# A change to a kernel

A Trainium2 kernel in raw Bass. Each change is traced through the code before it is run; then its result is given, and at the end why.

## The inputs

From the reference program:

~~~python
kernel_name = 'mk_gnn_preln_d2_gnn_r64_dba9a5'
~~~

The reference program's inputs, by name, type and shape:

~~~text
x: float32 [100000, 16]
src: int32 [50000]
dst: int32 [50000]
edge_attr_16: float32 [50000, 16]
edge_attr_8: float32 [50000, 8]
L0_gnn_W1: float32 [8, 64]
L0_gnn_b1: float32 [64]
L0_gnn_W2: float32 [64, 256]
L0_gnn_b2: float32 [256]
L0_gnn_root: float32 [16, 16]
L0_gnn_bias: float32 [16]
L0_gnn_ln_w: float32 [16]
L0_gnn_ln_b: float32 [16]
L1_gnn_W_msg: float32 [16, 256]
L1_gnn_b_msg: float32 [256]
L1_gnn_W_attn: float32 [16, 256]
L1_gnn_b_attn: float32 [256]
~~~

## The kernel

This version passes the check below. Parts that the changes do not touch are left out, as marked.

~~~python
from contextlib import ExitStack
import concourse.bass as bass
from concourse import mybir
F32 = mybir.dt.float32
I32 = mybir.dt.int32
BF16 = mybir.dt.bfloat16
ALU = mybir.AluOpType
ACT = mybir.ActivationFunctionType
X = mybir.AxisListType.X
N = 100000
E = 50000
C = 16
P = 125
T = E // P
CT = 8
CE = CT * P
NCH = T // CT
NP = N // P
NS = NP // NCH
W = C * C
HID = 64
K8 = 8
ENDS = 2 * T
EP = 100
EG = ENDS // EP
SPLITC = E // 8 // (NCH // 2)
NB = 10
NN = NP // NB
EPS = 1e-5
SKIP = float(1 << 20)
BIG = 3.0e38
LINKS1 = 20
STEPS = NCH * 4
class Chain:
    def __init__(self, sem):
        self.sem, self.count, self.loop = sem, 0, None
    def next(self):
        self.count += 1
        return self.now()
    def now(self):
        if self.loop is None:
            return self.count
        i, first, per = self.loop
        return i * per + (self.count - first * per)
    def enter(self, i, first, per):
        self.loop = (i, first, per)
        self.start = self.count
    def leave(self, times):
        per = self.loop[2]
        assert self.count - self.start == per, (self.count, self.start, per)
        self.count = self.start + times * per
        self.loop = None
def gnn_kernel(nc, x, src_cols, dst, dst_cols, ends, end_cols, ea16T, ea8T, W1, b1, W2, b2, root, bias, ln_w, ln_b,
               Wm, bm, Wa, ba, ident, fold, out, part=2):
    agg_tab = nc.dram_tensor("agg_tab", [N, C + 1], F32, kind="Internal").ap()
    ft_tab = nc.dram_tensor("ft_tab", [N, C], F32, kind="Internal").ap()
    x1_tab = nc.dram_tensor("x1_tab", [N, C], F32, kind="Internal").ap()
    stack_tab = nc.dram_tensor("stack_tab", [6 * C, E], BF16, kind="Internal").ap()
    flag_tab = nc.dram_tensor("flag_tab", [E], F32, kind="Internal").ap()
    row_tab = nc.dram_tensor("row_tab", [4, T, 2, W], F32, kind="Internal").ap()
    with ExitStack() as ctx:
        def sb(name, shape, dt=F32):
            return ctx.enter_context(nc.sbuf_tensor(name, shape, dt))
        def sem(name):
            return ctx.enter_context(nc.semaphore(name))
        def sem2(name):
            return [sem(f"{name}_even"), sem(f"{name}_odd")]
# ... lines 68 to 89 left out
        ARENA = 27400
        arena = sb("arena", [128, ARENA])
        place = [0]
        def carve(rows, cols, dt=F32):
            words = cols if dt != BF16 else cols // 2
            a = arena[0:rows, place[0]:place[0] + words]
            place[0] += words
            assert place[0] <= ARENA, place[0]
            return a if dt == F32 else a.bitcast(dt)
# ... lines 99 to 134 left out
        assert place[0] <= base
        place[0] = top0
        zero = carve(P, NP * (C + 1) // 8)
        place[0] = base
        ag = [carve(P, NN * (C + 1)).rearrange("p (n c) -> p n c", n=NN) for _ in range(2)]
        xn = [carve(P, NN * C).rearrange("p (n c) -> p n c", n=NN) for _ in range(2)]
        nt = [carve(P, NN * C).rearrange("p (n c) -> p n c", n=NN) for _ in range(3)]
        nq = carve(P, NN * C).rearrange("p (n c) -> p n c", n=NN)
        ns = [carve(P, NN * C) for _ in range(2)]
        nst = carve(P, 6 * NN).rearrange("p (k n) -> p k n", k=6)
        place[0] = 0
        src1 = [carve(P, CT, I32) for _ in range(2)]
        rows1 = [carve(P, CT * C).rearrange("p (t c) -> p t c", c=C) for _ in range(2)]
        h1 = [carve(P, CT * C).rearrange("p (t c) -> p t c", c=C) for _ in range(2)]
        sq1 = carve(P, CT * C).rearrange("p (t c) -> p t c", c=C)
        st1 = carve(P, 5 * CT).rearrange("p (k t) -> p k t", k=5)
        stk = [carve(6 * C + 3, CE, BF16) for _ in range(2)]
        flg = [carve(128, CE) for _ in range(2)]
        dsb = [carve(P, CE, I32) for _ in range(2)]
        dc1 = [carve(P, 2 * CT).rearrange("p (k t) -> p k t", k=2) for _ in range(2)]
        sc1 = [carve(P, CT, I32) for _ in range(2)]
        base1 = place[0]
        Sm = [carve(P, CT * P).rearrange("p (t e) -> p t e", t=CT) for _ in range(2)]
        Lm = [carve(P, CT * P).rearrange("p (t e) -> p t e", t=CT) for _ in range(2)]
        En = [carve(P, 4 * W).rearrange("p (t m w) -> p t m w", t=2, m=2) for _ in range(8)]
        Mx = [carve(128, 4 * P).rearrange("p (h e) -> p h e", h=2) for _ in range(2)]
        MT = [carve(P, 2 * W).rearrange("p (t w) -> p t w", t=2) for _ in range(2)]
        dd = [carve(P, 2 * W).rearrange("p (t w) -> p t w", t=2) for _ in range(2)]
        ex = [carve(P, 2 * W).rearrange("p (t w) -> p t w", t=2) for _ in range(2)]
        lnd = [carve(P, 2 * W).rearrange("p (t w) -> p t w", t=2) for _ in range(2)]
        Rd = [carve(P, 2 * W).rearrange("p (t w) -> p t w", t=2) for _ in range(2)]
        at = carve(P, 2 * W).rearrange("p (t w) -> p t w", t=2)
        wv = [carve(P, 2 * W).rearrange("p (t w) -> p t w", t=2) for _ in range(2)]
        arow = [carve(2, 2 * W) for _ in range(2)]
        vr = [carve(P, 2 * C).rearrange("p (t c) -> p t c", t=2) for _ in range(2)]
        fts = [carve(P, CT * C).rearrange("p (t c) -> p t c", t=CT) for _ in range(2)]
        top1, place[0] = place[0] - 2 * CT * C, base1
        rows4 = [carve(EP, EG * W).rearrange("p (g w) -> p g w", g=EG) for _ in range(4)]
        bound1 = carve(128, 6 * ENDS).rearrange("p (m h e) -> p m h e", m=3, h=2)
        bm_r = carve(128, 2 * ENDS).rearrange("p (h e) -> p h e", h=2)
        bm_nf, bm_sf = (carve(128, ENDS) for _ in range(2))
        end_ft = carve(EP, EG * C).rearrange("p (g c) -> p g c", g=EG)
        end_x1 = carve(EP, EG * C).rearrange("p (g c) -> p g c", g=EG)
        fin = [carve(P, NN * C) for _ in range(3)]
        assert place[0] <= top1, (place[0], top1)
        place[0] = base1
        bm_m, bm_x, bm_c, bm_w, bm_a = (carve(128, 2 * ENDS).rearrange("p (h e) -> p h e", h=2) for _ in range(5))
        assert place[0] <= base1 + 4 * EG * W
        bank = [ctx.enter_context(nc.psum_tensor(f"bank{i}", [128, 512], F32)) for i in range(8)]
        s_const = sem("s_const")
        s_dload = sem("s_dload")
        s_zero = sem("s_zero")
        s_zeroed = sem("s_zeroed")
        s_zeroed_ft = sem("s_zeroed_ft")
        s_flag = sem("s_flag")
        s_flagst = sem("s_flagst")
        s_root0 = sem("s_root0")
        s_ones = sem("s_ones")
        s_pad = sem("s_pad")
        s_wsplit = sem("s_wsplit")
        s_wstack = sem("s_wstack")
        s_dve = sem("s_dve")
        s_act = sem("s_act")
        s_cols = sem("s_cols")
        s_rootl = sem("s_rootl")
        s_rootok = sem("s_rootok")
        s_wf = sem("s_wf")
        l0_x = sem2("l0_x")
        l0_in = sem2("l0_in")
# ... lines 204 to 258 left out
        l1_at = sem("l1_at")
        l1_w = sem("l1_w")
        l1_F = sem("l1_F")
        l1_idx = sem2("l1_idx")
        l1_sc = sem("l1_sc")
        l1_S = sem("l1_S")
        l1_L = sem("l1_L")
        l1_ac = sem("l1_ac")
        l1_rowd = sem2("l1_rowd")
        l1_rowl = sem2("l1_rowl")
        l1_rowa = sem2("l1_rowa")
        b_in = sem("b_in")
        b_row = sem("b_row")
        b_T = sem("b_T")
        b_Tc = sem("b_Tc")
        l1_Fc = sem("l1_Fc")
        l1_put = sem2("l1_put")
        b_d = sem("b_d")
        b_x = sem("b_x")
# ... lines 278 to 280 left out
        b_x1 = sem("b_x1")
# ... lines 282 to 288 left out
        def wait_pos(eng, s, value):
            if not (isinstance(value, int) and value <= 0):
                eng.wait_ge(s, value)
        def valid(i, k):
            return not isinstance(i, int) or 0 <= 8 * i + k < STEPS
        def run_slots(eng, slot, chain=None, links=0):
            turns = STEPS // 8
            for k in range(16):
                slot(k // 8, k % 8)
# ... lines 298 to 308 left out
        def both(a):
            return a.rearrange("p (t w) -> p t w", t=2)
        block = ctx.enter_context(nc.Block())
        def bcast_rows(ap, rows, cols):
            return ap.rearrange("(a n) -> a n", a=1).broadcast_to([rows, cols])
        x_part = x.rearrange("(p n) c -> p (n c)", p=P)
        @block.sync
        def _(sp):
            def load(i, b):
                c = 2 * i + b
                if not (isinstance(i, int) and i == 0):
                    sp.wait_ge(l0_hx, c - 1)
                sp.dma_start(src0[b], src_cols[:, bass.ds(c * CT, CT)]).then_inc(l0_x[b], 16)
                sp.dma_start(xin[b][:, CT:, :].rearrange("p t c -> p (t c)"),
                             x_part[:, bass.ds(c * NS * C, NS * C)]).then_inc(l0_x[b], 16)
                if not (isinstance(i, int) and i == 0):
                    sp.wait_ge(l0_msg, c - 1)
                    sp.wait_ge(l0_z, c - 1)
                sp.dma_start(ea8[b], ea8T[:, bass.ds(c * CE, CE)]).then_inc(l0_in[b], 16)
                sp.dma_start(dstb[b], bcast_rows(dst[bass.ds(c * CE, CE)], P, CE)).then_inc(l0_in[b], 16)
                if b == 1:
                    if not (isinstance(i, int) and i == 0):
                        sp.wait_ge(sp_done, i)
                    sp.dma_start(spx, ea16T.rearrange("c (b n) -> (c b) n", b=8)[:, bass.ds(i * SPLITC, SPLITC)]
# ... lines 333 to 375 left out
            def load1(i, k):
                c, b = 2 * i + k // 4, (k % 8) // 4
                wait_pos(sp, l1_A, 8 * (c - 1))
                sp.sem_inc(l1_sp, 1)
                wait_pos(sp, l1_M, 4 * (c - 1))
                sp.sem_inc(l1_sp, 1)
                sp.dma_start(stk[b][0:6 * C, :], stack_tab[:, bass.ds(c * CE, CE)]).then_inc(l1_in[b], 16)
                sp.dma_start(flg[b], bcast_rows(flag_tab[bass.ds(c * CE, CE)], 128, CE)).then_inc(l1_in[b], 16)
                sp.dma_start(dsb[b], bcast_rows(dst[bass.ds(c * CE, CE)], P, CE)).then_inc(l1_in[b], 16)
            def load_idx(i, k):
                c, b = 2 * i + k // 4, (k % 8) // 4
                wait_pos(sp, l1_pre, c - 1)
                sp.sem_inc(l1_sp, 1)
                sp.dma_start(src1[b], src_cols[:, bass.ds(c * CT, CT)]).then_inc(l1_idx[b], 16)
            def rows_of(m, i, k):
                return row_tab[m, bass.ds(16 * i + 2 * k, 2), :, :].rearrange("t q w -> q t w")
            def slot(i, k):
                if valid(i, k - 6):
                    n, q = 8 * i + k - 6, k % 2
                    sp.wait_ge(l1_ac, n + 1)
                    sp.sem_inc(l1_sp, 1)
                    sp.dma_start(rows_of(3, i, k - 6), both(arow[q])).then_inc(l1_rowa[q], 16)
                if valid(i, k - 4):
                    n, q = 8 * i + k - 4, k % 2
                    sp.wait_ge(l1_ln, n + 1)
                    sp.sem_inc(l1_sp, 1)
                    sp.dma_start(rows_of(2, i, k - 4), lnd[q][0:P:P - 1, :, :]).then_inc(l1_rowl[q], 16)
                if valid(i, k - 2):
                    n, q = 8 * i + k - 2, k % 2
                    sp.wait_ge(l1_d, n + 1)
                    sp.sem_inc(l1_sp, 1)
                    sp.dma_start(rows_of(0, i, k - 2), En[(k - 2) % 8][0:P:P - 1, :, 1, :]).then_inc(l1_rowd[q], 16)
                    sp.dma_start(rows_of(1, i, k - 2), dd[q][0:P:P - 1, :, :]).then_inc(l1_rowd[q], 16)
                if k % 4 == 1 and valid(i, k + 3):
                    load1(i, k + 3)
                if k % 4 == 2 and valid(i, k + 6):
                    load_idx(i, k + 6)
            load_idx(0, 0)
# ... lines 414 to 416 left out
            for q in range(2):
                sp.wait_ge(l1_rowd[q], 16 * STEPS)
                sp.wait_ge(l1_rowl[q], 8 * STEPS)
                sp.wait_ge(l1_rowa[q], 8 * STEPS)
            sp.wait_ge(l1_F, STEPS)
            for m in range(4):
                sp.dma_start(rows4[m], row_tab[m, :, :, :].rearrange("t q w -> (t q) w")
                             .rearrange("(g p) w -> p g w", p=EP)).then_inc(b_in, 16)
            sp.wait_ge(l1_put[0], 128 * (NCH // 2))
            sp.wait_ge(l1_put[1], 128 * (NCH // 2))
            for k in range(NB + 2):
                if k < NB:
# ... lines 429 to 439 left out
        def _(pool):
            pool.memset(root_sb[:, :], 0.0).then_inc(s_root0, 1)
            pool.memset(zero, 0.0).then_inc(s_zero, 1)
            def gather(i, b):
                pool.wait_ge(l0_x[b], 32 * (i + 1))
                pool.sem_inc(l0_gate, 1)
                for t in range(CT):
                    pool.indirect_dma_start(out=xin[b][:, t, :], out_offset=None, in_=x,
                                            in_offset=bass.IndirectOffsetOnAxis(ap=src0[b][:, t:t + 1], axis=0)
                                            ).then_inc(l0_got[b], 16)
            def scatter(i, b):
                pool.wait_ge(s_zeroed, 128)
                pool.wait_ge(l0_segc, 2 * i + b + 1)
                pool.wait_ge(l0_sc, 2 * i + b + 1)
                pool.sem_inc(l0_gate, 1)
                for t in range(CT):
                    pool.indirect_dma_start(out=agg_tab, out_offset=bass.IndirectOffsetOnAxis(ap=sc0[b][:, t:t + 1], axis=0),
                                            in_=segs[b][:, t, :], in_offset=None,
                                            bounds_check=N - 1, oob_is_err=False).then_inc(l0_put[b], 16)
# ... lines 459 to 472 left out
            def weigh(k):
                r = nt[k % 3]
                pool.wait_ge(n_y, k + 1)
                pool.tensor_tensor(r, r, lnw_sb[:, :].rearrange("p (a c) -> p a c", a=1).broadcast_to([P, NN, C]),
                                   ALU.mult).then_inc(n_w, 1)
                pool.wait_ge(n_w, k + 1)
                pool.tensor_tensor(r, r, hb[:, k * NN * C:(k + 1) * NN * C].rearrange("p (n c) -> p n c", c=C),
                                   ALU.add).then_inc(n_z, 1)
            def residual(k):
                pool.wait_ge(n_silu, k + 1)
                pool.wait_ge(n_xin[k % 2], 16 * (k // 2 + 1))
                pool.tensor_tensor(hb[:, k * NN * C:(k + 1) * NN * C], ns[k % 2],
                                   xn[k % 2].rearrange("p n c -> p (n c)"), ALU.add).then_inc(n_x1, 1)
# ... lines 486 to 488 left out
                    residual(k - 1)
            residual(NB - 1)
            if part == 1:
                return
            pool.wait_ge(s_zeroed_ft, 128)
            pool.wait_ge(n_out, 16 * NB)
            def gather1(i, d):
                b = d % 2
                pool.wait_ge(l1_idx[b], 16 * (i + d // 2 + 1))
                wait_pos(pool, l1_pre, 2 * i + d - 1)
                pool.sem_inc(l1_gate, 1)
                for t in range(CT):
                    pool.indirect_dma_start(out=rows1[b][:, t, :], out_offset=None, in_=x1_tab,
                                            in_offset=bass.IndirectOffsetOnAxis(ap=src1[b][:, t:t + 1], axis=0)
                                            ).then_inc(l1_got[b], 16)
            def scatter1(i, d):
                b = d % 2
                pool.wait_ge(l1_Fc, 2 * i + d + 1)
                pool.wait_ge(l1_sc, 2 * i + d + 1)
                pool.sem_inc(l1_gate, 1)
                for t in range(CT):
                    pool.indirect_dma_start(out=ft_tab, out_offset=bass.IndirectOffsetOnAxis(ap=sc1[b][:, t:t + 1], axis=0),
                                            in_=fts[b][:, t, :], in_offset=None,
                                            bounds_check=N - 1, oob_is_err=False).then_inc(l1_put[b], 16)
            for c in range(4):
                gather1(0, c)
            with pool.Fori(1, NCH // 2 - 1) as i:
                gather1(i, 2)
                scatter1(i, -2)
                gather1(i, 3)
                scatter1(i, -1)
            for c in range(NCH - 4, NCH):
                scatter1(0, c)
            pool.wait_ge(l1_F, STEPS)
            for g in range(EG):
                pool.indirect_dma_start(out=end_x1[:, g, :], out_offset=None, in_=x1_tab,
                                        in_offset=bass.IndirectOffsetOnAxis(ap=idx_x[:, g:g + 1], axis=0)
                                        ).then_inc(b_x1, 16)
            for k in range(NB):
                pool.wait_ge(f_in[k % 3], 16 * (k // 3 + 1))
                pool.tensor_tensor(fin[k % 3], fin[k % 3], hb[:, k * NN * C:(k + 1) * NN * C], ALU.add
                                   ).then_inc(f_sum, 1)
            for k in range(3):
                pool.wait_ge(f_out[k], 16 * len(range(k, NB, 3)))
            pool.wait_ge(b_fc, 1)
            for g in range(EG):
                pool.indirect_dma_start(out=out, out_offset=bass.IndirectOffsetOnAxis(ap=idx_e[:, g:g + 1], axis=0),
                                        in_=end_ft[:, g, :], in_offset=None,
                                        bounds_check=N - 1, oob_is_err=False).then_inc(b_put, 16)
        @block.tensor
        def _(pe):
            pe.wait_ge(s_const, 16 * 6)
            pe.wait_ge(s_ones, 1)
            def weights(i, b, s):
                c = 2 * i + b
                if not (isinstance(i, int) and i == 0 and b == 0 and s < 2):
                    pe.wait_ge(l0_prod, 4 * c + s - 1)
                for k in range(2):
                    t = 2 * s + k
                    ins = pe.matmul(bank[s % 2][0:P, k * W:(k + 1) * W], hid[b][:, t * P:(t + 1) * P], w2_sb[:, :],
                                    start=True, stop=True)
                ins.then_inc(l0_w, 1)
            def hidden(i, d):
                b, c = d % 2, 2 * i + d
                pe.wait_ge(l0_in[b], 32 * (i + d // 2 + 1))
                wait_pos(pe, l0_h, c)
                for k in range(2):
                    ins = pe.matmul(bank[2 + k][0:HID, 0:CE // 2], w1_sb[:, :], ea8[b][:, k * CE // 2:(k + 1) * CE // 2],
                                    start=True, stop=True)
                ins.then_inc(l0_z, 1)
            def chunk(i, b, last=False):
                c = 2 * i + b
                pe.wait_ge(l0_h, c + 1)
                if b == 0 and isinstance(i, int) and i == 0:
                    pe.wait_ge(s_rootok, 1)
                for s in range(3):
# ... lines 565 to 576 left out
                wait_pos(pe, l0_rootc, c)
                if b == 0 and isinstance(i, int) and i == 0:
                    pe.wait_ge(s_rootok, 3)
                for g in range(2):
                    pe.matmul(bank[5][0:P, g * 128:(g + 1) * 128], hT[:, g, :], root_sb[:, :], start=True, stop=False)
                    ins = pe.matmul(bank[5][0:P, g * 128:(g + 1) * 128], ones_row[:, :], bias_row[:, :],
                                    start=False, stop=True)
                ins.then_inc(l0_root, 1)
                pe.wait_ge(l0_msg, c + 1)
                wait_pos(pe, l0_segc, c)
                for t in range(CT):
                    pe.matmul(bank[6][0:P, t * (C + 1):(t + 1) * (C + 1)], S0[b][:, t, :], msg[b][:, t, :],
                              start=True, stop=True)
                    ins = pe.matmul(bank[7][0:C + 1, 2 * t:2 * t + 2], msg[b][:, t, :], S0[b][:, t, 0:P:P - 1],
                                    start=True, stop=True)
                ins.then_inc(l0_seg, 1)
            hidden(0, 0)
# ... lines 594 to 598 left out
            chunk(NCH // 2 - 1, 0)
            chunk(NCH // 2 - 1, 1, last=True)
            pe.wait_ge(l0_run, 1)
            for g in range(EG):
# ... lines 603 to 610 left out
            def edge_weights(i, k, t):
                b, s = (k % 8) // 4, k % 4
                n = 8 * i + k
                if s == 0 and t == 0:
                    if isinstance(i, int):
                        pe.wait_ge(l1_in[b], 48 * (n // 8 + 1))
                    else:
                        pe.wait_ge(l1_in[b], 48 * (i + k // 8 + 1))
                wait_pos(pe, l1_e, 2 * n + t - 1)
                pe.matmul(bank[t][0:P, :], stk[b][:, (2 * s + t) * P:(2 * s + t + 1) * P], wstack[:, :],
                          start=True, stop=True).then_inc(l1_A, 1)
            def slot(i, k):
                if valid(i, k):
                    edge_weights(i, k, 0)
                if valid(i, k - 2):
                    n, q = 8 * i + k - 2, k % 2
                    pe.wait_ge(l1_M, n + 1)
# ... lines 628 to 632 left out
                    ins.then_inc(l1_MT, 1)
                if valid(i, k):
                    edge_weights(i, k, 1)
                if valid(i, k - 1):
                    n = 8 * i + k - 1
                    pe.wait_ge(l1_e, 2 * n + 2)
                    wait_pos(pe, l1_M, n)
                    for t in range(2):
                        for h in range(2):
                            ins = pe.transpose(bank[2][:, (2 * h + t) * P:(2 * h + t + 1) * P],
                                               En[(k - 1) % 8][:, t, 1, h * 128:(h + 1) * 128], ident_sb[0:P, 0:P])
                    ins.then_inc(l1_T, 1)
                if valid(i, k - 4):
                    n, q, b, s = 8 * i + k - 4, k % 2, ((k - 4) % 8) // 4, k % 4
                    pe.wait_ge(l1_ex, n + 1)
                    wait_pos(pe, l1_ln, n)
                    for t in range(2):
                        ins = pe.matmul(bank[5][0:P, t * W:(t + 1) * W], Sm[b][:, 2 * s + t, :], ex[q][:, t, :],
                                        start=True, stop=True)
                    ins.then_inc(l1_D, 1)
                if valid(i, k - 2):
                    n, q, b, s = 8 * i + k - 2, k % 2, ((k - 2) % 8) // 4, (k - 2) % 4
                    pe.wait_ge(l1_MTc, n + 1)
                    wait_pos(pe, l1_d, n)
                    pe.wait_ge(l1_L, n + 1)
                    for t in range(2):
                        ins = pe.matmul(bank[4][0:P, t * W:(t + 1) * W], Lm[b][:, 2 * s + t, :], MT[q][:, t, :],
                                        start=True, stop=True)
                    ins.then_inc(l1_B, 1)
                if valid(i, k - 5):
                    n, q, b, s = 8 * i + k - 5, (k - 5) % 2, ((k - 5) % 8) // 4, (k - 5) % 4
                    pe.wait_ge(l1_w, n + 1)
                    wait_pos(pe, l1_ac, n)
                    if s == 0:
                        wait_pos(pe, l1_Fc, 2 * i + (k - 5) // 4)
                    for t in range(2):
                        tt = 2 * s + t
                        pe.matmul(bank[6][0:P, b * 128 + tt * C:b * 128 + (tt + 1) * C], Sm[b][:, tt, :], vr[q][:, t, :],
                                  start=True, stop=True)
                        ins = pe.matmul(bank[7][0:2, t * W:(t + 1) * W], Sm[b][:, tt, 0:P:P - 1], wv[q][:, t, :],
                                        start=True, stop=True)
                    ins.then_inc(l1_F, 1)
            run_slots(pe, slot)
            pe.wait_ge(b_row, 2)
            pe.wait_ge(l1_Fc, NCH)
            for j in range(12):
                m, h, r = j // 4, j // 2 % 2, j % 2
                if j >= 8:
                    pe.wait_ge(b_Tc, j - 7)
                for g in range(4):
                    ins = pe.transpose(bank[j % 8][:, g * EP:(g + 1) * EP],
                                       rows4[(0, 2, 3)[m]][:, 4 * r + g, h * 128:(h + 1) * 128], ident_sb[0:EP, 0:EP])
                ins.then_inc(b_T, 1)
            pe.wait_ge(b_q, 1)
            for g in range(EG):
                for h in range(2):
                    ins = pe.matmul(bank[0][0:EP, g * C:(g + 1) * C], bm_a[:, h, g * EP:(g + 1) * EP], fold_sb[:, :],
                                    start=(h == 0), stop=(h == 1))
            ins.then_inc(b_f, 1)
        @block.scalar
        def _(act):
            def clear(tab, w, zeroed):
                eighth = NP * w // 8
                for k in range(8):
                    act.dma_start(tab.rearrange("(p n) c -> p (n c)", p=P)[:, k * eighth:(k + 1) * eighth],
                                  zero[:, 0:eighth]).then_inc(zeroed, 16)
            act.wait_ge(s_root0, 1)
            for n in range(8):
                act.dma_start(root_sb[n * C:(n + 1) * C, n * C:(n + 1) * C], root).then_inc(s_rootl, 16)
            act.dma_start(bias_row[0:1, :].rearrange("a (n c) -> a n c", c=C),
                          bias.rearrange("(a b n) -> a b n", a=1, b=1).broadcast_to([1, 8, C])).then_inc(s_rootl, 16)
            act.wait_ge(s_zero, 1)
            clear(agg_tab, C + 1, s_zeroed)
# ... lines 706 to 716 left out
            def hidden(i, d):
                b, c = d % 2, 2 * i + d
                act.wait_ge(l0_z, c + 1)
                wait_pos(act, l0_w, 4 * (c - 1))
                for k in range(2):
                    ins = nc.scalar.activation(hid[b][0:HID, k * CE // 2:(k + 1) * CE // 2],
                                               bank[2 + k][0:HID, 0:CE // 2], ACT.Silu, bias=b1_sb[:, 0:1])
                ins.then_inc(l0_h, 1)
            def chunk(i, b, last=False):
# ... lines 726 to 728 left out
                nc.scalar.activation(hT, bank[4][:, 0:256].rearrange("p (g e) -> p g e", g=2)[:, :, 0:P],
                                     ACT.Copy).then_inc(l0_htc, 1)
                if not last:
                    hidden(i, b + 1)
                act.wait_ge(l0_root, c + 1)
                nc.scalar.activation(rr[:, bass.ds(c * NS * C, NS * C)], bank[5][0:P, 0:NS * C],
                                     ACT.Copy).then_inc(l0_rootc, 1)
                act.wait_ge(l0_seg, c + 1)
                if not (isinstance(i, int) and i == 0):
                    act.wait_ge(l0_put[b], 128 * i)
                nc.scalar.activation(bound0[:, bass.ds(c * 2 * CT, 2 * CT)], bank[7][0:C + 1, 0:2 * CT], ACT.Copy)
                nc.scalar.activation(segs[b].rearrange("p t c -> p (t c)"), bank[6][0:P, 0:CT * (C + 1)],
                                     ACT.Copy).then_inc(l0_segc, 1)
                if b == 1:
                    act.wait_ge(sp_done, i + 1)
# ... lines 744 to 758 left out
            chunk(NCH // 2 - 1, 0)
            chunk(NCH // 2 - 1, 1, last=True)
            act.wait_ge(l0_runT, 1)
            nc.scalar.activation(end_seg.rearrange("p g c -> p (g c)"), bank[6][0:EP, 0:EG * (C + 1)],
                                 ACT.Copy).then_inc(l0_runc, 1)
            for k in range(NB + 1):
                if k < NB:
# ... lines 766 to 780 left out
            act.dma_start(x1_tab.rearrange("(p n) c -> p (n c)", p=P)[:, (NB - 1) * NN * C:],
                          hb[:, (NB - 1) * NN * C:]).then_inc(n_out, 16)
            if part == 1:
                act.dma_start(out.rearrange("(p n) c -> p (n c)", p=P), hb[:, :]).then_inc(n_out, 16)
                act.wait_ge(n_out, 16 * (NB + 1))
            if part == 1:
                return
            act.preload_act_table_set("natural_log_exp_and_others")
            def rows_squared(i, d):
                act.wait_ge(l1_c, 2 * i + d + 1)
                wait_pos(act, l1_v, 2 * i + d)
                nc.scalar.activation(sq1, rows1[d % 2], ACT.Square).then_inc(l1_q, 1)
            def rows_rstd(i, d):
                c = 2 * i + d
                act.wait_ge(l1_v, c + 1)
                wait_pos(act, l1_pre, c)
                nc.scalar.activation(st1[:, 2, :], st1[:, 1, :], ACT.Ln).then_inc(s_act, 1)
                act.wait_ge(s_act, c + 1)
                nc.scalar.activation(st1[:, 2, :], st1[:, 2, :], ACT.Exp, scale=-0.5).then_inc(l1_y, 1)
            rows_squared(0, 0)
            rows_rstd(0, 0)
            def slot(i, k):
                if k == 0:
                    act.preload_act_table_set("natural_log_exp_and_others")
                if valid(i, k - 2):
                    n, q = 8 * i + k - 2, k % 2
                    act.wait_ge(l1_MT, n + 1)
                    wait_pos(act, l1_B, n - 1)
                    nc.scalar.activation(MT[q], both(bank[3][0:P, :]), ACT.Copy).then_inc(l1_MTc, 1)
                if valid(i, k - 6):
                    n, q = 8 * i + k - 6, (k - 6) % 2
                    act.wait_ge(l1_F, n + 1)
                    wait_pos(act, l1_rowa[q], 8 * (n - (k - 6) % 2))
                    nc.scalar.activation(arow[q], bank[7][0:2, :], ACT.Copy).then_inc(l1_ac, 1)
                    if (k - 6) % 4 == 3:
                        b, c = ((k - 6) % 8) // 4, 2 * i + (k - 6) // 4
                        wait_pos(act, l1_put[b], 128 * (i + (k - 6) // 8))
                        nc.scalar.activation(fts[b].rearrange("p t c -> p (t c)"), bank[6][0:P, b * 128:(b + 1) * 128],
                                             ACT.Copy).then_inc(l1_Fc, 1)
                if valid(i, k - 1):
                    n, b, s = 8 * i + k - 1, ((k - 1) % 8) // 4, (k - 1) % 4
                    act.wait_ge(l1_S, 2 * i + (k - 1) // 4 + 1)
                    wait_pos(act, l1_B, n - 7)
                    for t in range(2 * s, 2 * s + 2):
                        ins = nc.scalar.activation(Lm[b][:, t, :], Sm[b][:, t, :], ACT.Copy,
                                                   scale=dc1[b][:, 1, t:t + 1])
                    ins.then_inc(l1_L, 1)
                if valid(i, k - 4):
                    n, q = 8 * i + k - 4, k % 2
                    act.wait_ge(l1_D, n + 1)
                    wait_pos(act, l1_rowl[q], 8 * (n - k % 2))
                    wait_pos(act, l1_at, n - 1)
                    nc.scalar.activation(lnd[q], both(bank[5][0:P, :]), ACT.Ln).then_inc(l1_ln, 1)
                    act.wait_ge(l1_ln, n + 1)
                    nc.scalar.activation(Rd[q], lnd[q], ACT.Exp, scale=-1.0).then_inc(l1_R, 1)
                if valid(i, k - 2):
                    n, q = 8 * i + k - 2, k % 2
                    act.wait_ge(l1_d, n + 1)
                    wait_pos(act, l1_at, n - 1)
                    nc.scalar.activation(ex[q], dd[q], ACT.Exp).then_inc(l1_ex, 1)
                if k % 4 == 1 and valid(i, k + 3):
                    rows_squared(i, k // 4 + 1)
                if k % 4 == 2 and valid(i, k + 2):
                    rows_rstd(i, k // 4 + 1)
            run_slots(act, slot)
            act.wait_ge(b_in, 64)
            nc.scalar.activation(rows4[2], rows4[2], ACT.Exp).then_inc(b_row, 1)
            for j in range(12):
                m, h, r = j // 4, j // 2 % 2, j % 2
                act.wait_ge(b_T, j + 1)
                nc.scalar.activation(bound1[:, m, h, r * 4 * EP:(r + 1) * 4 * EP], bank[j % 8][:, 0:4 * EP],
                                     ACT.Copy).then_inc(b_Tc, 1)
            act.wait_ge(b_d, 1)
            nc.scalar.activation(bm_c[:, :, :], bm_c[:, :, :], ACT.Exp).then_inc(b_x, 1)
# ... lines 855 to 861 left out
        def _(dve):
            ch = Chain(s_dve)
            V = nc.vector
            def link(ins):
                ins.then_inc(s_dve, 1)
                dve.wait_ge(s_dve, ch.next())
            def rstd(y, v, t, total):
                link(V.tensor_scalar(v, total, 1.0 / C, EPS, ALU.mult, ALU.add))
                link(V.tensor_scalar(y.bitcast(I32), v.bitcast(I32), -0.5, 1597463007.0, ALU.mult, ALU.add))
                for _ in range(3):
                    link(V.scalar_tensor_tensor(t, y, -0.5, v, ALU.mult, ALU.mult))
                    link(V.tensor_tensor(t, t, y, ALU.mult))
                    link(V.scalar_tensor_tensor(y, t, 1.5, y, ALU.add, ALU.mult))
            def mark(ins):
                ins.then_inc(s_dve, 1)
                return ch.next()
            def wide(a, rows):
                return a.rearrange("p (n a) -> p n a", a=1).broadcast_to([P, rows, C])
# ... lines 880 to 913 left out
            def centre(a, rows, groups, nth):
                m = cen[0:rows, 0:groups]
                a3 = a.rearrange("p (g o) -> p g o", o=C)
                link(V.tensor_reduce(m, a3, X, ALU.add))
                V.scalar_tensor_tensor(a3, m.rearrange("p (g a) -> p g a", a=1).broadcast_to([rows, groups, C]),
                                       -1.0 / C, a3, ALU.mult, ALU.add).then_inc(s_rootok, 1)
                dve.wait_ge(s_rootok, nth)
# ... lines 921 to 925 left out
            R = CT + NS
            def layernorm(xi):
                tot, v, y, t = (st[:, k, :] for k in range(4))
                link(V.tensor_reduce(tot, xi, X, ALU.add))
                link(V.scalar_tensor_tensor(xi, wide(tot, R), -1.0 / C, xi, ALU.mult, ALU.add))
                link(V.tensor_tensor(sq, xi, xi, ALU.mult))
                link(V.tensor_reduce(tot, sq, X, ALU.add))
                rstd(y, v, t, tot)
                return y
            def chunk(i, b):
# ... lines 936 to 938 left out
                y = layernorm(xin[b])
                if not (isinstance(i, int) and i == 0 and b == 0):
                    dve.wait_ge(l0_ht, c)
                V.scalar_tensor_tensor(hx, xin[b], 0.0, wide(y, R), ALU.max, ALU.mult).then_inc(l0_hx, 1)
# ... lines 943 to 945 left out
                link(V.tensor_copy(dc0, col_f[:, bass.ds(c, 1), 0, :].rearrange("p a t -> p (a t)")))
                if not (isinstance(i, int) and i == 0):
                    dve.wait_ge(l0_seg, c - 1)
                dve.wait_ge(l0_in[b], 32 * (i + 1))
# ... lines 950 to 960 left out
                ins.then_inc(l0_msg, 1)
                if not (isinstance(i, int) and i == 0):
                    dve.wait_ge(l0_put[b], 128 * i)
                V.tensor_copy(sc0[b], col_i[:, bass.ds(c, 1), :].rearrange("p a t -> p (a t)")).then_inc(l0_sc, 1)
                if b == 1:
                    dve.wait_ge(sp_in, 16 * (i + 1))
                    if not (isinstance(i, int) and i == 0):
                        dve.wait_ge(sp_out, 96 * i)
                    link(V.tensor_copy(spb[:, 0, :], spx))
# ... lines 970 to 993 left out
            def mean_and_root(k):
                a, r = ag[k % 2], nt[k % 3]
                dve.wait_ge(n_in[k % 2], 16 * (k // 2 + 1))
                link(V.tensor_scalar(cnt, a[:, :, C:C + 1].rearrange("p n a -> p (n a)"), 1.0, None, ALU.max))
                link(V.reciprocal(rc, cnt))
                if k >= 3:
                    dve.wait_ge(n_silu, k - 2)
                link(V.tensor_tensor(r, a[:, :, 0:C], wide(rc, NN), ALU.mult))
                V.tensor_tensor(r, r, rr[:, k * NN * C:(k + 1) * NN * C].rearrange("p (n c) -> p n c", c=C),
                                ALU.add).then_inc(n_row, 1)
            def normalise(k):
                dve.wait_ge(n_sq, k + 1)
                link(V.tensor_reduce(tot, nq, X, ALU.add))
                rstd(y, v, t, tot)
                V.tensor_tensor(nt[k % 3], nt[k % 3], wide(y, NN), ALU.mult).then_inc(n_y, 1)
                dve.wait_ge(n_y, k + 1)
# ... lines 1010 to 1021 left out
            def rows_sum(i, d):
                dve.wait_ge(l1_got[d % 2], 128 * (i + d // 2 + 1))
                return mark(V.tensor_reduce(tot1, rows1[d % 2], X, ALU.add))
            def rows_centred(i, d, after):
                xi = rows1[d % 2]
                dve.wait_ge(s_dve, after)
                V.scalar_tensor_tensor(xi, wide(tot1, CT), -1.0 / C, xi, ALU.mult, ALU.add).then_inc(l1_c, 1)
            def rows_squares(i, d):
                dve.wait_ge(l1_q, 2 * i + d + 1)
                return mark(V.tensor_reduce(tot1, sq1, X, ALU.add))
            def rows_variance(i, d, after):
                dve.wait_ge(s_dve, after)
                V.tensor_scalar(v1, tot1, 1.0 / C, EPS, ALU.mult, ALU.add).then_inc(l1_v, 1)
            def newton_a(i, d):
                dve.wait_ge(l1_y, 2 * i + d + 1)
                return mark(V.scalar_tensor_tensor(t1, y1, -0.5, v1, ALU.mult, ALU.mult))
            def newton_b(after):
                dve.wait_ge(s_dve, after)
                return mark(V.tensor_tensor(t1, t1, y1, ALU.mult))
            def newton_c(after):
                dve.wait_ge(s_dve, after)
                return mark(V.scalar_tensor_tensor(u1, t1, 1.5, y1, ALU.add, ALU.mult))
            def rows_relu(i, d, after):
                c, b = 2 * i + d, d % 2
                dve.wait_ge(s_dve, after)
                V.scalar_tensor_tensor(h1[b], rows1[b], 0.0, wide(u1, CT), ALU.max, ALU.mult).then_inc(l1_pre, 1)
                wait_pos(dve, l1_L, 4 * (c - 1))
                link(V.tensor_copy(dc1[b], col_f[:, bass.ds(c, 1), :, :].rearrange("p a k t -> p (a k) t")))
            def same_segment(i, b):
                c = 2 * i + b
                wait_pos(dve, l1_F, 4 * (c - 1))
                V.tensor_tensor(Sm[b], dsb[b].rearrange("p (t e) -> p t e", e=P),
                                dc1[b][:, 0, :].rearrange("p (t a) -> p t a", a=1).broadcast_to([P, CT, P]),
                                ALU.is_equal).then_inc(l1_S, 1)
            def slot(i, k):
                if valid(i, k):
                    n, b, s = 8 * i + k, k // 4, k % 4
                    wait_pos(dve, l1_rowd[k % 2], 16 * (n - 6 - k % 2))
                    if k % 4 == 0:
                        dve.wait_ge(l1_pre, 2 * i + b + 1)
                for t in range(2):
                    if valid(i, k):
                        dve.wait_ge(l1_A, 2 * n + t + 1)
                        V.tensor_tensor(En[k % 8][:, t, :, :].rearrange("p m (i o) -> p m i o", o=C),
                                        bank[t][0:P, :].rearrange("p (m i o) -> p m i o", m=2, o=C),
                                        h1[b][:, 2 * s + t, :].rearrange("p (m i o) -> p m i o", m=1, o=1)
                                        .broadcast_to([P, 2, C, C]), ALU.mult).then_inc(l1_e, 1)
                    n5, q5 = 8 * i + k - 5, (k - 5) % 2
                    if t == 0 and valid(i, k - 5):
                        dve.wait_ge(l1_at, n5 + 1)
                        wait_pos(dve, l1_F, n5 - 1)
                        weighted = mark(V.tensor_tensor(wv[q5], at, En[(k - 5) % 8][:, :, 0, :], ALU.mult))
                    if t == 1 and valid(i, k - 5):
                        dve.wait_ge(s_dve, weighted)
                        V.tensor_reduce(vr[q5], wv[q5].rearrange("p t (i o) -> p t o i", i=C), X, ALU.add
                                        ).then_inc(l1_w, 1)
                if k % 4 == 1 and valid(i, k - 9):
                    c, b = 2 * i + (k - 9) // 4, ((k - 9) % 8) // 4
                    wait_pos(dve, l1_put[b], 128 * (i + (k - 9) // 8))
                    V.tensor_copy(sc1[b], col_i[:, bass.ds(c, 1), :].rearrange("p a t -> p (a t)")).then_inc(l1_sc, 1)
                ln, d = valid(i, k - k % 4 + 4), k // 4 + 1
                if ln and k % 4 == 1:
                    m = rows_sum(i, d)
                if ln and k % 4 == 2:
                    m = rows_squares(i, d)
                if ln and k % 4 == 3:
                    m = newton_a(i, d)
                if valid(i, k - 1):
                    n, b, s, q = 8 * i + k - 1, ((k - 1) % 8) // 4, (k - 1) % 4, (k - 1) % 2
                    dve.wait_ge(l1_T, n + 1)
                    wait_pos(dve, l1_MT, n - 1)
                    for h in range(2):
                        ins = V.tensor_tensor_scan(Mx[q][:, h, :], flg[b][:, 2 * s * P:(2 * s + 2) * P],
                                                   bank[2][:, h * 2 * P:(h + 1) * 2 * P], 0.0, ALU.min, ALU.max)
                    ins.then_inc(l1_M, 1)
                if ln and k % 4 == 1:
                    rows_centred(i, d, m)
                if ln and k % 4 == 2:
                    rows_variance(i, d, m)
                if ln and k % 4 == 3:
                    m = newton_b(m)
                if valid(i, k - 2):
                    n, q = 8 * i + k - 2, k % 2
                    dve.wait_ge(l1_B, n + 1)
                    wait_pos(dve, l1_ex, n - 1)
                    wait_pos(dve, l1_rowd[q], 16 * (n - k % 2))
                    V.tensor_tensor(dd[q], En[(k - 2) % 8][:, :, 1, :], both(bank[4][0:P, :]),
                                    ALU.subtract).then_inc(l1_d, 1)
                if ln and k % 4 == 3:
                    m = newton_c(m)
                if valid(i, k - 4):
                    n, q = 8 * i + k - 4, k % 2
                    dve.wait_ge(l1_R, n + 1)
                    V.tensor_tensor(at, ex[q], Rd[q], ALU.mult).then_inc(l1_at, 1)
                if ln and k % 4 == 3:
                    rows_relu(i, d, m)
                if valid(i, k) and k % 4 == 0:
                    same_segment(i, k // 4)
            m = rows_sum(0, 0)
            rows_centred(0, 0, m)
            m = rows_squares(0, 0)
            rows_variance(0, 0, m)
            m = newton_a(0, 0)
            m = newton_b(m)
            m = newton_c(m)
            rows_relu(0, 0, m)
            run_slots(dve, slot, ch, LINKS1)
            dve.wait_ge(b_in, 64)
            V.tensor_tensor(rows4[0], rows4[0], rows4[1], ALU.subtract).then_inc(b_row, 1)
            V.tensor_scalar(bm_nf, live_e[:, :], 2.0, -1.0, ALU.mult, ALU.add)
            link(V.tensor_scalar(bm_sf, same_e[:, :], 2.0, -1.0, ALU.mult, ALU.add))
            V.tensor_scalar(bm_nf, bm_nf, BIG, None, ALU.mult)
            link(V.tensor_scalar(bm_sf, bm_sf, BIG, None, ALU.mult))
            dve.wait_ge(b_Tc, 12)
            V.memset(bm_c[:, :, 0:1], 0.0)
            for h in range(2):
                link(V.tensor_tensor(bm_m[:, h, :], bound1[:, 0, h, :], bm_nf, ALU.min))
                link(V.tensor_tensor_scan(bm_x[:, h, :], bm_sf, bm_m[:, h, :], 0.0, ALU.min, ALU.max))
                link(V.tensor_tensor(bm_c[:, h, 1:], bm_x[:, h, :-1], bm_x[:, h, 1:], ALU.subtract))
                link(V.tensor_scalar(bm_c[:, h, :], bm_c[:, h, :], 0.0, None, ALU.min))
                ins = V.tensor_tensor(bm_w[:, h, :], bm_m[:, h, :], bm_x[:, h, :], ALU.subtract)
            ins.then_inc(b_d, 1)
            dve.wait_ge(b_x, 2)
            for h in range(2):
                link(V.tensor_tensor(bm_c[:, h, :], bm_c[:, h, :], same_e[:, :], ALU.mult))
                link(V.tensor_tensor(bm_w[:, h, :], bm_w[:, h, :], bound1[:, 1, h, :], ALU.mult))
                link(V.tensor_tensor(bm_a[:, h, :], bm_w[:, h, :], bound1[:, 2, h, :], ALU.mult))
                V.tensor_tensor_scan(bm_x[:, h, :], bm_c[:, h, :], bm_w[:, h, :], 0.0, ALU.mult, ALU.add
# ... lines 1150 to 1159 left out
_OUTS = [((N, C), 'float32')]
PART = 2
def kernel(**inputs):
# ... lines 1163 to 1170 left out
    sent = {
# ... lines 1172 to 1179 left out
        "fold": _np.tile(_np.eye(C, dtype=_np.float32), (8, 1)),
    }
    arrays, args = {}, []
    for name, value in sent.items():
        value = _np.ascontiguousarray(value)
        arrays[f"in_{name}_dram"] = value
        args.append(nc.dram_tensor(f"in_{name}_dram", value.shape, _mybir.dt.from_np(value.dtype),
                                   kind="ExternalInput").ap())
    for i, (shape, dtype) in enumerate(_OUTS):
        args.append(nc.dram_tensor(f"out_{i}_dram", shape, _mybir.dt.from_np(_np.dtype(dtype)),
# ... lines 1190 to 1194 left out
~~~

## The check

Each version is built for the chip and then run in the instruction-level simulator with its race detector on. The run must end, and the outputs must be finite and agree with the reference within bounds. A version can fail by a data race, a semaphore race, a deadlock, NaN or inf, wrong values, a read of memory that it has not written, or a refusal by the build. The simulator fills memory that was never written with NaN and refuses most reads of bytes that still belong to an earlier tile. The race detector takes semaphore waits and drains, with what follows from them, as order. Queue order serves between TensorE's matmuls and transposes, except in the row-tile case below; on another engine it does not order a compute instruction's write after an earlier compute instruction's read, whatever the distance. It also counts as data races, when nothing orders them, two engines on one PSUM bank and 32-partition quadrant, reads included; two matmuls from different row tiles of one tiling mode into one bank and quadrant; and two Pool instructions in which different Q7 cores both read or both write the same 16 partitions, the cores being counted from each operand's start partition. A wait on an engine's compute instruction covers its earlier compute instructions. Most reads of SBUF or PSUM bytes last written under another tensor's name are refused, padding included.

## Change 1, to the kernel above

~~~diff
--- before.py
+++ after.py
@@ -29,7 +29,7 @@
 EPS = 1e-5
 SKIP = float(1 << 20)
 BIG = 3.0e38
-LINKS1 = 20
+LINKS1 = 12
 STEPS = NCH * 4
 class Chain:
     def __init__(self, sem):
@@ -166,7 +166,6 @@
         at = carve(P, 2 * W).rearrange("p (t w) -> p t w", t=2)
         wv = [carve(P, 2 * W).rearrange("p (t w) -> p t w", t=2) for _ in range(2)]
         arow = [carve(2, 2 * W) for _ in range(2)]
-        vr = [carve(P, 2 * C).rearrange("p (t c) -> p t c", t=2) for _ in range(2)]
         fts = [carve(P, CT * C).rearrange("p (t c) -> p t c", t=CT) for _ in range(2)]
         top1, place[0] = place[0] - 2 * CT * C, base1
         rows4 = [carve(EP, EG * W).rearrange("p (g w) -> p g w", g=EG) for _ in range(4)]
@@ -520,6 +519,10 @@
             for c in range(NCH - 4, NCH):
                 scatter1(0, c)
             pool.wait_ge(l1_F, STEPS)
+            for q in range(2):
+                pool.wait_ge(l1_rowd[q], 16 * STEPS)
+                pool.wait_ge(l1_rowl[q], 8 * STEPS)
+                pool.wait_ge(l1_rowa[q], 8 * STEPS)
             for g in range(EG):
                 pool.indirect_dma_start(out=end_x1[:, g, :], out_offset=None, in_=x1_tab,
                                         in_offset=bass.IndirectOffsetOnAxis(ap=idx_x[:, g:g + 1], axis=0)
@@ -667,8 +670,9 @@
                         wait_pos(pe, l1_Fc, 2 * i + (k - 5) // 4)
                     for t in range(2):
                         tt = 2 * s + t
-                        pe.matmul(bank[6][0:P, b * 128 + tt * C:b * 128 + (tt + 1) * C], Sm[b][:, tt, :], vr[q][:, t, :],
-                                  start=True, stop=True)
+                        for g in range(0, W, 4 * C):
+                            pe.matmul(bank[6][0:P, tt * 4 * C:(tt + 1) * 4 * C], Sm[b][:, tt, :],
+                                      wv[q][:, t, g:g + 4 * C], start=(g == 0), stop=(g == W - 4 * C))
                         ins = pe.matmul(bank[7][0:2, t * W:(t + 1) * W], Sm[b][:, tt, 0:P:P - 1], wv[q][:, t, :],
                                         start=True, stop=True)
                     ins.then_inc(l1_F, 1)
@@ -812,11 +816,6 @@
                     act.wait_ge(l1_F, n + 1)
                     wait_pos(act, l1_rowa[q], 8 * (n - (k - 6) % 2))
                     nc.scalar.activation(arow[q], bank[7][0:2, :], ACT.Copy).then_inc(l1_ac, 1)
-                    if (k - 6) % 4 == 3:
-                        b, c = ((k - 6) % 8) // 4, 2 * i + (k - 6) // 4
-                        wait_pos(act, l1_put[b], 128 * (i + (k - 6) // 8))
-                        nc.scalar.activation(fts[b].rearrange("p t c -> p (t c)"), bank[6][0:P, b * 128:(b + 1) * 128],
-                                             ACT.Copy).then_inc(l1_Fc, 1)
                 if valid(i, k - 1):
                     n, b, s = 8 * i + k - 1, ((k - 1) % 8) // 4, (k - 1) % 4
                     act.wait_ge(l1_S, 2 * i + (k - 1) // 4 + 1)
@@ -1070,14 +1069,13 @@
                     if t == 0 and valid(i, k - 5):
                         dve.wait_ge(l1_at, n5 + 1)
                         wait_pos(dve, l1_F, n5 - 1)
-                        weighted = mark(V.tensor_tensor(wv[q5], at, En[(k - 5) % 8][:, :, 0, :], ALU.mult))
-                    if t == 1 and valid(i, k - 5):
-                        dve.wait_ge(s_dve, weighted)
-                        V.tensor_reduce(vr[q5], wv[q5].rearrange("p t (i o) -> p t o i", i=C), X, ALU.add
-                                        ).then_inc(l1_w, 1)
+                        V.tensor_tensor(wv[q5], at, En[(k - 5) % 8][:, :, 0, :], ALU.mult).then_inc(l1_w, 1)
                 if k % 4 == 1 and valid(i, k - 9):
                     c, b = 2 * i + (k - 9) // 4, ((k - 9) % 8) // 4
+                    dve.wait_ge(l1_F, 4 * (c + 1))
                     wait_pos(dve, l1_put[b], 128 * (i + (k - 9) // 8))
+                    V.tensor_reduce(fts[b], bank[6][0:P, :].rearrange("p (t g o) -> p t o g", t=CT, o=C), X, ALU.add
+                                    ).then_inc(l1_Fc, 1)
                     V.tensor_copy(sc1[b], col_i[:, bass.ds(c, 1), :].rearrange("p a t -> p (a t)")).then_inc(l1_sc, 1)
                 ln, d = valid(i, k - k % 4 + 4), k // 4 + 1
                 if ln and k % 4 == 1:
@@ -1112,6 +1110,7 @@
                 if valid(i, k - 4):
                     n, q = 8 * i + k - 4, k % 2
                     dve.wait_ge(l1_R, n + 1)
+                    wait_pos(dve, l1_w, n)
                     V.tensor_tensor(at, ex[q], Rd[q], ALU.mult).then_inc(l1_at, 1)
                 if ln and k % 4 == 3:
                     rows_relu(i, d, m)
~~~

### Trace

1. Hunks in order.
   - `LINKS1` goes 20 → 12 (the s_dve increments per loop turn).
   - The `vr` carve goes, moving `fts` and `top1` down 64 words.
   - Pool gains waits on `l1_rowd`, `l1_rowl`, `l1_rowa` before the `end_x1` gathers.
   - PE replaces one 16-column matmul by four accumulating 64-column ones into `bank[6]`, 64 columns per `tt`.
   - ACT loses the `fts` copy with its `l1_put` wait and `l1_Fc` increment.
   - DVE: `wv` increments `l1_w` directly, the `vr` reduction goes, and a reduction `bank[6]` → `fts[b]` takes over `l1_Fc`.
   - DVE: `at` gains a wait on `l1_w`.

2. LINKS1. The builder asserts `self.count - self.start == per`. Per eight slots, k=1,5 mark `rows_sum` (2), k=2,6 mark `rows_squares` (2), and k=3,7 mark newton a, b, c plus the link in `rows_relu` (8). That makes 12, and the removed `weighted` marks were 8 of the old 20. The body of `run_slots` is partly left out, but the assertion is shown and 12 satisfies it.

3. Space. From base1: Sm 2000, Lm 2000, En 8192, Mx 1000, MT, dd, ex, lnd and Rd 1024 each, at 512, wv 1024, arow 1024. So top1 = base1+20872 words. The tail needs rows4 8192, bound1 4800, bm_r 1600, bm_nf and bm_sf 1600, end_ft and end_x1 256, fin 3840: 20288. The assertion holds with 584 words left, and `fts` (20872 to 21128) is overlaid by nothing in the tail.

4. Pool waits. Each `l1_rowd[q]` gets two DMAs of 16 over 100 steps, 3200 = 16·200; `rowl` and `rowa` get 1600 = 8·200. All are reachable, since SP itself waits for the same totals. `end_x1` at 16320 to 16448 lies over `lnd[0]` (16264 to 16776), whose row DMAs read it, so the new waits order that read before the gather.

5. PE arithmetic. `range(0, W, 4 * C)` gives g = 0, 64, 128, 192; start at 0, stop at 192. Column j of the 64 sums wv columns j, j+64, j+128, j+192. The reduce views the bank as `(t g o)` with t=8, o=16, hence g=4, and adds the four. Together that is all 16 values of i for each o, as `vr` had it, since the segment matmul is linear. tt runs 0 to 7 over a chunk, so all 512 columns are written before the read.

6. Does start on the next tt destroy an earlier sum? The Trainium skill's PSUM page says `first_mm` clears the written bits of the whole bank in the touched quadrants, not the data. Each tt's four matmuls are consecutive in that bank (the bank 7 matmul is elsewhere), so every group is closed when the next one starts. Sums of earlier tt values survive as data.

7. The operands of the reduce are one PSUM input on VectorE with three free dims (strides 64, 1, 16) and an fp32 output to SBUF `[125, 8, 16]`, matching `fts[b]`. This is a legal read, and the last axis is the one reduced.

8. Bank 6 is no longer split by b. Can chunk c+1 overwrite chunk c, or meet the reading DVE in the bank? At s == 0 PE has `wait_pos(pe, l1_Fc, 2 * i + (k - 5) // 4)`, which is the chunk number, so all earlier chunks are evacuated. DVE reads after `dve.wait_ge(l1_F, 4 * (c + 1))`. For c=0, DVE waits for 4 and PE step 4 waits for Fc 1; for c=49, DVE waits for 200. Both directions are closed.

9. Does that pair deadlock? DVE does chunk c in slot 4c+9; the needed F of step 4c+3 is in PE slot 4c+8. That F needs `l1_w` 4c+4 (DVE slot 4c+8), `l1_ac` 4c+3 (ACT slot 4c+8), and before it B of step 4c+6, which needs MTc, L and `l1_d` 4c+6 (DVE slot 4c+7). MT in PE slot 4c+8 needs M of step 4c+6, DVE slot 4c+7. Nothing needs DVE slot 4c+9. Conversely PE slot 4c+9 issues both `edge_weights` before its F waits for Fc, so DVE passes its `l1_A` waits first.

10. The `l1_put` wait: for chunk c it asks 128·(c//2), the scatter of chunk c−2, released by Fc at slot 4c+1. The gather ahead of it on Pool, of chunk c+2, needs `l1_pre` c+1, DVE slot 4c−1. It sits in the same slot where ACT waited before, so it resolves. It also guards `fts[b]` against the earlier scatter's read.

11. Removed wait on `weighted`: what did it order on DVE? `at` was read by wv and rewritten in the same slot. Now `wait_pos(dve, l1_w, n)` with n = k−4: wv in that slot is step k−5, raising l1_w to k−4. At k=4 the wait is skipped with no earlier reader; at slot 203 it is 199, already raised. It covers earlier DVE instructions too, so `En[k % 8]`, read by wv five slots after its write and rewritten eight slots after it, is ordered. The same waits cover h1, read by En and rewritten by `rows_relu`.

12. wv rewrite: PE is the sole reader, and `wait_pos(dve, l1_F, n5 - 1)` covers step n5−2, the same buffer. `ins.then_inc(l1_F, 1)` hangs on the last matmul of the step; the skill's TensorE page says matmuls complete in program order, so the new ones are included. The raw result in wv reaches PE through `l1_w`, now attached to its producer.

13. l1_Fc moved from ACT to DVE: which orders went with it? PE's tail writes bank 7, last read by ACT into `arow`. PE used Fc NCH for that, but also has `pe.wait_ge(b_row, 2)`; one of the two increments is ACT's `rows4[2]` Exp, later on ACT than the `arow` copy. Bank 6 itself is covered by Fc NCH from DVE. Bank 6's layer-0 reader on ACT precedes ACT's `l1_ex`, for which PE waits before its first F. SP's `rows4` loads wait for the row semaphores, its later ones for `l1_put` too; Pool still has Fc and sc before scattering `fts`. l1_Fc has one incrementing engine, so no wait is ambiguous.

14. Weighing. The riskiest access is the DVE read of the whole single-buffered bank 6, closed by `l1_F` on one side and PE's `l1_Fc` wait on the other. The next is the WAR on `at`, closed by the new `l1_w` wait. No race, hang or value error was found in the printed lines; the forecast is that the version passes.

Verdict before the run: it passes the check (chance of passing: 89 in 100).

### Result

The version passed the check.

## Why change 1 passed

A near version failed with a data race:

~~~text
RaceCondition: Single-core race (core 0)
WRITE(arena) without proper synchronization with prior op READ(arena) that updates l1_rowl_even to 1600, but this WRITE only waited on l1_rowl_even >= 1584. Both are SDMA packets (numbered per (queue, engine) ring, over the whole run, in the order their producers registered them): prior is packets on HWDGE queue of SP (qSPDynamicHW) engines 0,1 (#1254 on engine 0); current is packets on SWDGE queue 0 (qPoolDynamic) engines 0,1,2,3,4,5,6,7,8,9 (#1608 on engine 0): different DMA queues, and nothing but a waited semaphore orders packets across queues. Remedy: wait the earlier DMA's semaphore befo [cut]
[cut]
~~~

From that version to this one:

~~~diff
--- before.py
+++ after.py
@@ -520,4 +520,8 @@
                 scatter1(0, c)
             pool.wait_ge(l1_F, STEPS)
+            for q in range(2):
+                pool.wait_ge(l1_rowd[q], 16 * STEPS)
+                pool.wait_ge(l1_rowl[q], 8 * STEPS)
+                pool.wait_ge(l1_rowa[q], 8 * STEPS)
             for g in range(EG):
                 pool.indirect_dma_start(out=end_x1[:, g, :], out_offset=None, in_=x1_tab,
~~~

The weakest place is the first gather into `end_x1`. From `base1`, `end_x1` spans words 16320 to 16448, inside `lnd[0]` (16264 to 16776), which SP's row-2 DMAs read. The last even-step DMA, step 198, raises `l1_rowl[0]` to 8·200 = 1600.

The near version differs only in lacking the loop of six Pool waits, three for each parity. Its message shows a Pool SWDGE write of the arena with `l1_rowl_even` known only to 1584. The message does not name the tiles, so `lnd[0]` and `end_x1` are likely the pair. ACT's last even wait, `8 * (n - k % 2)` at n = 198, gives exactly 1584. Now `pool.wait_ge(l1_rowl[q], 8 * STEPS)` asks 1600.

In the earlier kernel the likely protection (not run apart) was ACT's old `l1_Fc` copy. It followed the step-199 wait `l1_rowa[1]` ≥ 1584, met by step 197's DMA, issued by SP after step 198's `lnd` DMA on the same queue. Pool inherited that through `scatter1`. With `l1_Fc` on DVE the chain is lost: step 199's F needs only ACT's step 198, hence step 196's row DMA, issued earlier.

The deciding rule is in the message: only a waited semaphore orders packets across queues. The single-buffered `bank[6]` is held by `l1_F` and PE's `l1_Fc` wait.

On a chip. No chip run of this version is shown, and a pass in the simulator leaves that open.

The trace in hindsight. The forecast was right. Step 4 decided it: it placed `end_x1` over `lnd[0]` and let the new waits, at 1600 and 3200, order the row DMAs' reads before the gather. Step 13 asked which orders left with ACT's `l1_Fc` but did not list the one the near version likely lost, Pool's order behind ACT's step-199 `l1_rowa` wait; the waits of step 4 cover it. Step 2 rested partly on `run_slots`, left out, and on the printed assertion; the clean build settles the count of 12. The run also settles, for the simulator, the shared `bank[6]`, the `at` rewrite and the slot ordering of steps 8 to 11.

To carry over. When a semaphore's increment moves to another engine, list the waits the old engine had passed before it, DMA completions included, and check whether a later overlay of the same arena bytes relied on them. Compare each DMA semaphore's final total with the value the overwriting queue has actually waited for.
